# A change to a kernel

A Trainium2 kernel in Tile for eight cores. Each change is traced through the code before it is run; then its result is given, and at the end why.

## The reference

~~~python
import numpy as np
import jax
import jax.numpy as jnp
def _softmax(x, axis=-1):
    return jax.nn.softmax(x, axis=axis)
def _gelu(x):
    return jax.nn.gelu(x, approximate=True)
def _silu(x):
    return jax.nn.silu(x)
def _sigmoid(x):
    return jax.nn.sigmoid(x)
def _layernorm(x, axis=-1, eps=1e-5):
    m = jnp.mean(x, axis=axis, keepdims=True)
    v = jnp.var(x, axis=axis, keepdims=True)
    return (x - m) / jnp.sqrt(v + eps)
def _scatter_add(tgt, idx, src, axis=0):
    return tgt.at[idx].add(src)
def _segment_sum(src, seg, n):
    return jax.ops.segment_sum(src, seg, n)
kernel_name = 'mk_metaformer_d1_conv_nchw256_f18715'
def setup_float32(seed: int = 0):
    np.random.seed(seed)
    _w = jnp.asarray
    def _rec_inputs():
        import jax
        import jax.numpy as jnp
        _gk = jax.random.key(0)
        x = -0.000929 + 1 * jax.random.normal(jax.random.fold_in(_gk, 1), (1, 256, 64, 64), jnp.float32)
        return x
    x = _rec_inputs()
    def _L0_conv_setup():
        import jax, jax.numpy as jnp
        import numpy as np
        N_FEAT = 256
        NUM_HEADS = 8
        EPS = 1e-12
        def _l2norm(t):
            n = jnp.linalg.norm(t, axis=-1, keepdims=True)
            return t / jnp.maximum(n, EPS)
        key = jax.random.key(0)
        k1, k2, k3 = jax.random.split(key, 3)
        b, c, h, w = (1, N_FEAT, 64, 64)
        x = jax.random.normal(k1, (b, c, h, w), dtype=jnp.float32)
        w_qkv = jax.random.normal(k2, (3 * c, c), dtype=jnp.float32) * (1.0 / np.sqrt(c))
        w_proj = jax.random.normal(k3, (c, c), dtype=jnp.float32) * (1.0 / np.sqrt(c))
        temperature = jnp.ones((NUM_HEADS, 1, 1), dtype=jnp.float32)
        return {'x': x, 'w_qkv': w_qkv, 'w_proj': w_proj, 'temperature': temperature}
    _L0_conv_all = _L0_conv_setup()
    _L0_conv_in = {k: v for k, v in _L0_conv_all.items() if k in ('w_qkv', 'w_proj', 'temperature', )}
    del _L0_conv_all
    def _L0_ffn_setup():
        import jax, jax.numpy as jnp
        import numpy as np
        N_EXPERTS = 8
        TOP_K = 2
        key = jax.random.key(0)
        ks = jax.random.split(key, 5)
        B, T, C, E, H = (8, 2048, 256, 8, 682)
        scale = 1.0 / np.sqrt(C)
        return {'x': jax.random.normal(ks[0], (B, T, C), dtype=jnp.float32), 'router_w': jax.random.normal(ks[1], (E, C), dtype=jnp.float32) * scale, 'w1': jax.random.normal(ks[2], (E, H, C), dtype=jnp.float32) * scale, 'w2': jax.random.normal(ks[3], (E, C, H), dtype=jnp.float32) * (1.0 / np.sqrt(H)), 'w3': jax.random.normal(ks[4], (E, H, C), dtype=jnp.float32) * scale}
    _L0_ffn_all = _L0_ffn_setup()
    _L0_ffn_in = {k: v for k, v in _L0_ffn_all.items() if k in ('router_w', 'w1', 'w2', 'w3', )}
    del _L0_ffn_all
    return {
        "x": x,
        "L0_conv_w_qkv": _L0_conv_in["w_qkv"],
        "L0_conv_w_proj": _L0_conv_in["w_proj"],
        "L0_conv_temperature": _L0_conv_in["temperature"],
        "L0_ffn_router_w": _L0_ffn_in["router_w"],
        "L0_ffn_w1": _L0_ffn_in["w1"],
        "L0_ffn_w2": _L0_ffn_in["w2"],
        "L0_ffn_w3": _L0_ffn_in["w3"],
    }
def reference_float32(x, L0_conv_w_qkv, L0_conv_w_proj, L0_conv_temperature, L0_ffn_router_w, L0_ffn_w1, L0_ffn_w2, L0_ffn_w3):
    import jax
    import jax.numpy as jnp
    def _L0_conv_ref(x, w_qkv, w_proj, temperature):
        import jax, jax.numpy as jnp
        import numpy as np
        N_FEAT = 256
        NUM_HEADS = 8
        EPS = 1e-12
        def _l2norm(t):
            n = jnp.linalg.norm(t, axis=-1, keepdims=True)
            return t / jnp.maximum(n, EPS)
        b, c, h, w = x.shape
        heads = temperature.shape[0]
        d = c // heads
        hw = h * w
        xf = x.reshape(b, c, hw)
        qkv = jnp.einsum('oc,bcs->bos', w_qkv, xf)
        qkv = qkv.reshape(b, 3, heads, d, hw)
        q, k, v = (qkv[:, 0], qkv[:, 1], qkv[:, 2])
        q = jnp.swapaxes(q, -2, -1)
        k = jnp.swapaxes(k, -2, -1)
        v = jnp.swapaxes(v, -2, -1)
        q = _l2norm(q)
        k = _l2norm(k)
        attn = jnp.einsum('bhsd,bhtd->bhst', q, k) * temperature[None]
        attn = jax.nn.softmax(attn, axis=-1)
        out = jnp.einsum('bhst,bhtd->bhsd', attn, v)
        out = out.transpose(0, 2, 1, 3).reshape(b, c, h, w)
        out = jnp.einsum('oc,bchw->bohw', w_proj, out)
        return out
    def _L0_ffn_ref(x, router_w, w1, w2, w3):
        import jax, jax.numpy as jnp
        import numpy as np
        N_EXPERTS = 8
        TOP_K = 2
        B, T, C = x.shape
        flat = x.reshape(-1, C)
        logits = flat @ router_w.T
        probs = jax.nn.softmax(logits, axis=-1)
        topk_probs, topk_idx = jax.lax.top_k(probs, TOP_K)
        topk_probs = topk_probs / (jnp.sum(topk_probs, axis=-1, keepdims=True) + 1e-09)
        onehot = jax.nn.one_hot(topk_idx, N_EXPERTS, dtype=flat.dtype)
        gates = jnp.einsum('nk,nke->ne', topk_probs, onehot)
        h1 = jnp.einsum('nc,ehc->neh', flat, w1)
        h3 = jnp.einsum('nc,ehc->neh', flat, w3)
        h = jax.nn.silu(h1) * h3
        y = jnp.einsum('neh,ech->nec', h, w2)
        out = jnp.einsum('ne,nec->nc', gates, y)
        return out.reshape(B, T, C)
    def _gn(v, G=32, eps=1e-5):
        B_, C_, H_, W_ = v.shape
        g = v.reshape(B_, G, C_ // G, H_, W_)
        m = jnp.mean(g, axis=(2, 3, 4), keepdims=True)
        s = jnp.var(g, axis=(2, 3, 4), keepdims=True)
        return ((g - m) / jnp.sqrt(s + eps)).reshape(v.shape)
    def _ln_c(v, eps=1e-6):
        m = jnp.mean(v, axis=1, keepdims=True)
        s = jnp.var(v, axis=1, keepdims=True)
        return (v - m) / jnp.sqrt(s + eps)
    def _ln_t(v, eps=1e-5):
        m = jnp.mean(v, axis=-1, keepdims=True)
        s = jnp.var(v, axis=-1, keepdims=True)
        return (v - m) / jnp.sqrt(s + eps)
    def _to_tokens(v):
        B_, C_, H_, W_ = v.shape
        return v.reshape(B_, C_, H_ * W_).transpose(0, 2, 1)
    def _from_tokens(t, like):
        B_, C_, H_, W_ = like.shape
        return t.transpose(0, 2, 1).reshape(B_, C_, H_, W_)
    x = x + _L0_conv_ref(_ln_c(x), L0_conv_w_qkv, L0_conv_w_proj, L0_conv_temperature)
    t = _to_tokens(x)
    t = t + _L0_ffn_ref(_ln_t(t), L0_ffn_router_w, L0_ffn_w1, L0_ffn_w2, L0_ffn_w3)
    x = _from_tokens(t, x)
    return x
_drawn_inputs = setup_float32
def setup_float32(seed=0):
    import zlib
    import numpy as np
    out = dict(_drawn_inputs(seed))
    spreads = {'L0_conv_temperature': (1.0, 0.2)}
    factors = {}
    for name, (base, spread) in spreads.items():
        noise = np.random.default_rng([zlib.crc32(name.encode()), seed]).standard_normal(out[name].shape)
        drawn = base * np.exp(spread * noise) if base else spread * noise
        out[name] = jnp.asarray(drawn.astype(out[name].dtype))
    for name, factor in factors.items():
        out[name] = (out[name] * factor).astype(out[name].dtype)
    return out
def setup_inputs():
    return {k: jnp.asarray(v).astype(jnp.bfloat16) for k, v in setup_float32(0).items()}
def reference(**inputs):
    out = reference_float32(**{k: v.astype(jnp.float32) for k, v in inputs.items()})
    return jax.tree.map(lambda v: v.astype(jnp.bfloat16), out)
~~~

## The kernel

This version passes the check below. Parts that the changes do not touch are left out, as marked.

~~~python
import numpy as np
import concourse.bass as bass
import concourse.tile as tile
from concourse import mybir
from concourse.masks import make_identity
F32 = mybir.dt.float32
I32 = mybir.dt.int32
BF = mybir.dt.bfloat16
ALU = mybir.AluOpType
ACT = mybir.ActivationFunctionType
AX = mybir.AxisListType
ONE2 = float(np.frombuffer(np.uint32(0x3F803F80).tobytes(), np.float32)[0])
P = 128
C = 256
S = 4096
NT = S // P
D = 32
E = 8
H = 682
HP = 768
HT = HP // P
WF = 4 * HP + HT * C
TSAFE = 30.0
CAP = 64
GROUPS = [list(range(8))]
GT = 8
def input_shard_spec():
    return {}
def kernel(tc, ins, outs):
# ... lines 30 to 52 left out
    ):
        qx = big.tile([P, S], BF, name="qx")
        kx = big.tile([P, S], BF, name="kx")
        qkv = big.tile([P, NT, 161], BF, name="qkv")
        wmine = big.tile([P, WF], BF, name="wmine")
        xown = big.tile([P, 2, 16, D], BF, name="xown")
        wex = big.tile([P, E, WF], BF, name="wex")
        wq_nat = const.tile([96, C], BF, name="wq_nat")
        t_sb = const.tile([P, 1], BF, name="t_sb")
        tf = const.tile([P, 1], F32, name="tf")
        wp_nat = const.tile([P, 2, C], BF, name="wp_nat")
        tall = const.tile([1, E], BF, name="tall")
        flag = const.tile([1, 1], I32, name="flag")
        ovf = const.tile([1, 8], F32, name="ovf")
        ovr = const.tile([1, E, 8], F32, name="ovr")
        tri = const.tile([P, P], BF, name="tri")
        iota = const.tile([P, CAP], F32, name="iota")
        r_nat = const.tile([E, C], BF, name="r_nat")
        ident = const.tile([P, P], BF, name="ident")
        ident32 = const.tile([P, P], F32, name="ident32")
        wall = const.tile([P, 2, 97], BF, name="wall")
        onesc = const.tile([P, 1], BF, name="onesc")
        warm = const.tile([P, 512], BF, name="warm")
        dum = const.tile([P, 1], F32, name="dum")
        wpT = const.tile([P, 2, C], BF, name="wpT")
        rT = const.tile([P, 2, E], F32, name="rT")
        with tc.sbuf_pool(name="xp", bufs=1) as xp:
            x_sb = xp.tile([P, 2, S], BF, name="x_sb")
            xsq = xp.tile([P, 2, S], BF, name="xsq")
            w2n = xp.tile([P, 2, HP], BF, name="w2n")
            w3n = xp.tile([P, HT, C], BF, name="w3n")
            w1n = xp.tile([P, HT, C], BF, name="w1n")
# ... lines 85 to 93 left out
            HM = 5 * P
# ... lines 95 to 113 left out
            tabs = small.tile([1, 2], F32, name="tabs")
# ... lines 115 to 122 left out
            wps = ps_m.tile([P, 512], F32, name="m")
            for i in range(16):
                nc.tensor.matmul(wps[:], lhsT=warm[:, 0:P], rhs=warm[:], start=True, stop=True)
            wsum = small.tile([96, 1], F32, name="wsum")
            nc.vector.reduce_sum(wsum[:], wq_nat[:], axis=AX.X)
            wmean = small.tile([96, 1], F32, name="wmean")
            nc.vector.tensor_scalar(out=wmean[:], in0=wsum[:], scalar1=1.0 / C, scalar2=None, op0=ALU.mult)
            wcen = small.tile([96, C], BF, name="wcen")
            nc.vector.tensor_scalar(out=wcen[:], in0=wq_nat[:], scalar1=wmean[:], scalar2=None, op0=ALU.subtract)
            wtp = ps_av.tile([P, 2, 96], BF, name="wtp", tag="av")
# ... lines 133 to 140 left out
            def order_after(inst, before):
                tc.add_manual_dep(inst.ins, before.ins.name, mybir.DependencyInfo(mybir.DependencyClass.NoSync, mybir.DependencyReason.SCHED_ONLY), reason="engine order")
            xr = x_sb[:].rearrange("p k (h c j) -> p k j h c", j=16, h=2)
            xqr = xsq[:].rearrange("p k (h c j) -> p k j h c", j=16, h=2)
            def rsqrt(y, v, n, shape):
                sh = small.tile([P] + shape, I32, name="sh")
                nc.vector.tensor_scalar(out=sh[0:n], in0=v.bitcast(I32), scalar1=1, scalar2=None, op0=ALU.logical_shift_right)
                nc.vector.tensor_scalar(out=y.bitcast(I32), in0=sh[0:n], scalar1=-1.0, scalar2=1597463007.0, op0=ALU.mult, op1=ALU.add)
                yy = small.tile([P] + shape, F32, name="yy")
                for _ in range(2):
                    nc.vector.tensor_tensor(out=yy[0:n], in0=y, in1=y, op=ALU.mult)
                    nc.vector.scalar_tensor_tensor(out=yy[0:n], in0=yy[0:n], scalar=-0.5, in1=v, op0=ALU.mult, op1=ALU.mult)
                    nc.vector.scalar_tensor_tensor(out=y, in0=yy[0:n], scalar=1.5, in1=y, op0=ALU.add, op1=ALU.mult)
            def qkv_group(g, after=None):
                gp = [ps_h.tile([P, 4, P], F32, name="h")[:] for _ in range(2)]
                sqt = work.tile([P, GT, 2, 32], F32, name="sqt")
                n2 = small.tile([P, GT, 2], F32, name="n2")
                sm = small.tile([P, GT, 2], F32, name="sm")
# ... lines 159 to 171 left out
                m2 = small.tile([P, GT], F32, name="m2")
                nc.vector.tensor_tensor(out=m2[:], in0=sm[:, :, 0], in1=sm[:, :, 0], op=ALU.mult)
                var = small.tile([P, GT], F32, name="var")
                nc.vector.tensor_tensor(out=var[:], in0=sm[:, :, 1], in1=m2[:], op=ALU.subtract)
                nf = small.tile([P, GT, 3], F32, name="nf")
                nc.vector.tensor_scalar(out=nf[:, :, 2], in0=var[:], scalar1=0.0, scalar2=1e-6, op0=ALU.max, op1=ALU.add)
                nc.vector.scalar_tensor_tensor(out=nf[:, :, 0:2], in0=nf[:, :, 2:3].broadcast_to([P, GT, 2]), scalar=1e-24, in1=n2[:], op0=ALU.mult, op1=ALU.max)
                f = small.tile([P, GT, 3], F32, name="f")
                if g == 0:
                    rf = small.tile([P, GT, 3], F32, name="rf")
# ... lines 182 to 195 left out
                tk = (ps_av.tile([P, GT * P], BF, name="tk", tag="av") if g == 0 else ps_m.tile([P, GT * P], BF, name="m"))
                if g == 0:
                    tq = ps_m.tile([P, GT * P], BF, name="m")
# ... lines 199 to 210 left out
            def q_rows(g):
                c0 = g * GT * P
                tq = ps_m.tile([P, GT * P], BF, name="m")
                for i in range(GT):
                    nc.tensor.transpose(tq[:, i * P:(i + 1) * P], qkv[:, g * GT + i, 0:P], ident[:])
                nc.vector.tensor_scalar(out=qx[:, c0:c0 + GT * P], in0=tq[:], scalar1=tf[:], scalar2=None, op0=ALU.mult)
            def attention(j0, nr, hooks={}, split=(0, 0), guard=False):
                sc = nr * 256
                tb = max(1, 1024 // sc)
                qk_mm = []
                av = ps_av.tile([P, 2 * nr, 33], F32, name="av")
                def scores(t):
                    if t in hooks:
                        hooks[t](qk_mm)
                    sp = ps_s.tile([P, tb, sc], F32, name="sp")
                    for b in range(tb):
                        for h0 in range(0, sc, 512):
                            w = min(512, sc - h0)
                            o = j0 * 256 + h0
                            if guard:
                                r, pos = slice(0, 64), (0, 0)
                            elif split[0] <= t < split[1]:
                                p0 = 64 * (h0 // 512 % 2)
                                r, pos = slice(p0, p0 + 64), (p0, 0)
                            else:
                                r, pos = slice(0, P), (0, 0)
                            mm = nc.tensor.matmul(sp[:, b, h0:h0 + w], lhsT=kx[r, (t + b) * P:(t + b + 1) * P], rhs=qx[r, o:o + w], start=True, stop=True, tile_position=pos)
                        qk_mm.append(mm)
                    return sp
                ahead = [scores(0), scores(tb)]
                for t in range(0, NT, tb):
                    sp = ahead.pop(0)
                    pt = ptp.tile([P, tb, sc], BF, name="pt")
                    nc.scalar.activation(pt[:], sp[:], ACT.Exp, scale=1.0 if guard or split[0] <= t < split[1] else 0.5)
                    if t + 2 * tb < NT:
                        ahead.append(scores(t + 2 * tb))
                    for b in range(tb):
                        for s in range(2 * nr):
                            nc.tensor.matmul(av[:, s, :], lhsT=pt[:, b, s * P:(s + 1) * P], rhs=qkv[:, t + b, 128:161],
                                             start=(t + b == 0 and s == 0), stop=(t + b == NT - 1), skip_group_check=True)
                rc = small.tile([P, 2 * nr], F32, name="rc")
                nc.vector.reciprocal(rc[:], av[:, :, 32])
                a_sb = work.tile([P, 2, nr, D], BF, name="a_sb")
                for half in range(2):
                    nc.vector.tensor_tensor(
                        out=a_sb[:, half, :, :], in0=av[:].rearrange("p (j h) d -> p j h d", h=2)[:, :, half, 0:32],
                        in1=rc[:].rearrange("p (j h) -> p j h", h=2)[:, :, half].unsqueeze(2).broadcast_to([P, nr, 32]), op=ALU.mult)
                return a_sb
            def weights_prep():
                for k in range(2):
                    tp = ps_m.tile([P, 2, P], BF, name="m")
# ... lines 262 to 264 left out
                rn32 = small.tile([E, C], F32, name="rn32")
                nc.vector.tensor_copy(rn32[:], r_nat[:])
                rsum = small.tile([E, 1], F32, name="rsum")
                nc.vector.reduce_sum(rsum[:], rn32[:], axis=AX.X)
                nc.vector.tensor_scalar(out=rsum[:], in0=rsum[:], scalar1=1.0 / C, scalar2=None, op0=ALU.mult)
                nc.vector.tensor_scalar(out=rn32[:], in0=rn32[:], scalar1=rsum[:], scalar2=None, op0=ALU.subtract)
                tpr = ps_m.tile([P, 2, E], F32, name="m")
                for k in range(2):
                    nc.tensor.transpose(tpr[:, k, :], rn32[:, k * P:(k + 1) * P], ident32[0:E, 0:E])
                nc.vector.tensor_copy(rT[:], tpr[:])
                for wi, wn in enumerate((w1n, w3n)):
                    tp = ps_s.tile([P, 2 * HP], BF, name="sp")
                    for k in range(2):
                        for t in range(HT):
                            nc.tensor.transpose(tp[:, k * HP + t * P:k * HP + (t + 1) * P], wn[:, t, k * P:(k + 1) * P], ident[:])
                    o = wi * 2 * HP
                    if wi == 0:
                        nc.scalar.activation(wmine[:, o:o + 2 * HP], tp[:], ACT.Copy)
                    else:
                        nc.vector.tensor_copy(wmine[:, o:o + 2 * HP], tp[:])
                tp = ps_s.tile([P, 2 * HP], BF, name="sp")
                for t in range(HT):
                    for k in range(2):
                        nc.tensor.transpose(tp[:, t * C + k * P:t * C + (k + 1) * P], w2n[:, k, t * P:(t + 1) * P], ident[:])
                nc.vector.tensor_copy(wmine[:, 4 * HP:], tp[:])
                with tc.collective(replica_groups=GROUPS, shared_outs=[wex[:]], sems=1) as cc:
                    (sem,) = cc.sems
                    inc = cc.remote_dma_broadcast_einops(wex[:], wmine[:], remote_sem=sem, repeat="R p f -> S p R f")
                    cc.wait_inc(sem, inc, acquire=[wex[:]])
            qkv_group(0)
            weights_prep()
            prev = attention(0, 4, {1: lambda q: qkv_group(1, q[0]), 8: lambda q: qkv_group(2, q[4]), 16: lambda q: qkv_group(3, q[12])}, (0, NT))
            for g in range(1, NT // GT):
                q_rows(g)
        with tc.sbuf_pool(name="late", bufs=2) as late:
            def norm_route(pm, tag, lhs_a, lhs_x, n, x1name, dense=True):
                def pt_(shape, dt=F32):
                    return pm.tile(shape, dt, name="m", tag=tag)
                x1 = pt_([P, C])
                for k in range(2):
                    nc.tensor.matmul(x1[0:n, k * P:(k + 1) * P], lhsT=lhs_x(k), rhs=ident[:], start=(k == 0), stop=False, skip_group_check=True)
                for half in range(2):
                    nc.tensor.matmul(x1[0:n, :], lhsT=lhs_a(half), rhs=wpT[:, half, :], start=False, stop=(half == 1), skip_group_check=True)
                acc = late.tile([P, C], F32, name=x1name, bufs=4 if x1name == "acc4" else 1)
                nc.vector.tensor_copy(acc[0:n], x1[0:n, :])
                bs = small.tile([P, 6], F32, name="bs")
                nc.vector.bn_stats(bs[0:n], x1[0:n, :])
                tps = pt_([P, 2, P])
                for k in range(2):
                    nc.tensor.transpose(tps[:, k, 0:n], acc[0:n, k * P:(k + 1) * P], ident32[0:n, 0:n])
                tc32 = late.tile([P, 2, P], F32, name="tc32", bufs=1)
                nc.vector.tensor_copy(tc32[:, :, 0:n], tps[:, :, 0:n])
                mv = small.tile([P, 2], F32, name="mv")
                nc.vector.bn_aggr(mv[0:n], bs[0:n])
                ve = small.tile([P, 1], F32, name="ve")
                nc.vector.tensor_scalar(out=ve[0:n], in0=mv[0:n, 1:2], scalar1=1e-5, scalar2=None, op0=ALU.add)
                lg = pt_([P, E])
                for k in range(2):
                    nc.tensor.matmul(lg[0:n], lhsT=tc32[:, k, 0:n], rhs=rT[:, k, :], start=(k == 0), stop=(k == 1))
                l = small.tile([P, E], F32, name="l")
                nc.vector.tensor_copy(l[0:n], lg[0:n])
                mx = small.tile([P, 8], F32, name="mx")
                nc.vector.max(mx[0:n], l[0:n])
                if not dense:
                    mk = small.tile([P, E], BF, name="mk")
                    nc.vector.tensor_scalar(out=mk[0:n], in0=l[0:n], scalar1=mx[0:n, 1:2], scalar2=None, op0=ALU.is_ge)
                rs = small.tile([P, 1], F32, name="rs")
                rsqrt(rs[0:n], ve[0:n], n, [1])
                ls = small.tile([P, E], F32, name="ls")
                nc.vector.tensor_scalar(out=ls[0:n], in0=l[0:n], scalar1=mx[0:n, 0:1], scalar2=rs[0:n], op0=ALU.subtract, op1=ALU.mult)
                ex = small.tile([P, E], F32, name="ex")
                zz = small.tile([P, 1], F32, name="zz")
                nc.scalar.activation(ex[0:n], ls[0:n], ACT.Exp, accum_out=zz[0:n])
                if dense:
                    tt = late.tile([P, C], F32, name="tt", bufs=1)
                    nc.vector.tensor_scalar(out=tt[0:n], in0=acc[0:n], scalar1=mv[0:n, 0:1], scalar2=rs[0:n], op0=ALU.subtract, op1=ALU.mult)
                    tpb = pt_([P, 2, P])
                    for k in range(2):
                        nc.tensor.transpose(tpb[:, k, 0:n], tt[0:n, k * P:(k + 1) * P], ident32[0:n, 0:n])
                    tcb = late.tile([P, 2, P], BF, name="tcb")
                    nc.vector.tensor_copy(tcb[:, :, 0:n], tpb[:, :, 0:n])
                else:
                    tcb = late.tile([P, C], BF, name="ttb", bufs=4)
                    nc.vector.tensor_scalar(out=tcb[0:n], in0=acc[0:n], scalar1=mv[0:n, 0:1], scalar2=rs[0:n], op0=ALU.subtract, op1=ALU.mult)
                em = small.tile([P, E], F32, name="em")
                s2 = small.tile([P, 1], F32, name="s2")
                nc.vector.scalar_tensor_tensor(out=em[0:n], in0=l[0:n], scalar=mx[0:n, 1:2], in1=ex[0:n], op0=ALU.is_ge, op1=ALU.mult, accum_out=s2[0:n])
                den = small.tile([P, 1], F32, name="den")
                nc.vector.scalar_tensor_tensor(out=den[0:n], in0=zz[0:n], scalar=1e-9, in1=s2[0:n], op0=ALU.mult, op1=ALU.add)
                rd = small.tile([P, 1], F32, name="rd")
                nc.vector.reciprocal(rd[0:n], den[0:n])
                gt = small.tile([P, E], F32, name="gt")
                nc.vector.tensor_scalar(out=gt[0:n], in0=em[0:n], scalar1=rd[0:n], scalar2=None, op0=ALU.mult)
                if dense:
                    return acc, tcb, gt
                gb = small.tile([P, E], BF, name="gb", bufs=4)
                nc.vector.tensor_copy(gb[0:n], gt[0:n])
                return acc, tcb, gb, mk
            def route(c, a_sb):
                tok = slice(4 * c, 4 * c + 4)
                acc, ttb, gb, mk = norm_route(
                    ps_m, "m", lambda half: a_sb[:, half, :, :].rearrange("p j d -> p (j d)"),
                    lambda k: xown[:, k, tok, :].rearrange("p j d -> p (j d)"), P, "acc4", dense=False)
                ps = ps_m.tile([P, 2, E], F32, name="m")
                nc.tensor.matmul(ps[:, 0, :], lhsT=tri[:], rhs=mk[:], start=True, stop=True)
                nc.tensor.matmul(ps[0:1, 1, :], lhsT=onesc[:], rhs=mk[:], start=True, stop=True)
                pm = small.tile([P, E], F32, name="pm")
                nc.vector.scalar_tensor_tensor(out=pm[:], in0=ps[:, 0, :], scalar=1.0, in1=mk[:], op0=ALU.add, op1=ALU.mult)
                dm = late.tile([P, E, CAP], BF, name="dm")
                nc.vector.tensor_tensor(out=dm[:], in0=iota[:].unsqueeze(1).broadcast_to([P, E, CAP]), in1=pm[:].unsqueeze(2).broadcast_to([P, E, CAP]), op=ALU.is_equal)
                cm = small.tile([1, 1], F32, name="cm")
                nc.vector.tensor_reduce(out=cm[:], in_=ps[0:1, 1, :], axis=AX.X, op=ALU.max)
                nc.vector.tensor_scalar(out=ovf[:, c + 1:c + 2], in0=cm[:], scalar1=float(CAP), scalar2=None, op0=ALU.is_gt)
                return dict(c=c, acc=acc, ttb=ttb, gb=gb, dm=dm)
            def dispatch(st):
                dm, gb = st["dm"], st["gb"]
                pair = [dm[:, 2 * g:2 * g + 2, :].rearrange("p e c -> p (e c)") for g in range(E // 2)]
                xg = late.tile([P, 2, 2, 2, P], BF, name="xg", bufs=2)
                for g2 in range(2):
                    xp_ = ps_h.tile([P, 2, 2, P], F32, name="h")
                    for g in range(2):
                        for k in range(2):
                            nc.tensor.matmul(xp_[:, g, k, :], lhsT=st["ttb"][:, k * P:(k + 1) * P], rhs=pair[2 * g2 + g], start=True, stop=True)
                    nc.vector.tensor_copy(xg[:, g2], xp_[:])
                tp = ps_m.tile([P, E // 2, P], BF, name="m")
                for g in range(E // 2):
                    nc.tensor.transpose(tp[:, g, :], pair[g], ident[:])
                dt = late.tile([P, E // 2, P], BF, name="dt")
                nc.vector.tensor_copy(dt[:], tp[:])
                gp = ps_m.tile([P, E // 2, 2], F32, name="m")
                for g in range(E // 2):
                    nc.tensor.matmul(gp[:, g, :], lhsT=pair[g], rhs=gb[:, 2 * g:2 * g + 2], start=True, stop=True)
                gs = small.tile([P, E // 2], F32, name="gsl")
                for i in range(2):
                    pl = slice(i * CAP, (i + 1) * CAP)
                    nc.vector.tensor_scalar(out=gs[pl], in0=gp[pl, :, i], scalar1=0.5, scalar2=None, op0=ALU.mult)
                ysb = late.tile([P, E // 2, C], BF, name="ysb", bufs=1)
                st.update(xg=xg, dt=dt, gs=gs, ysb=ysb)
            def experts(st, wide, junk=None):
                gs, ysb, xg = st["gs"], st["ysb"], st["xg"]
                for g in range(E // 2):
                    hTs = []
                    for i in range(2):
                        e = 2 * g + i
                        hT = late.tile([P, HT, CAP], BF, name="hT", bufs=4)
                        hTs.append(hT)
                        for t0, nt, pool in ([(0, HT, ps_s)] if wide and i else [(0, 3, ps_h), (3, 3, ps_h)]):
                            if pool is ps_s:
                                hf = ps_s.tile([P, 2, 512], F32, name="sp")
                                hh = hf[:, :, 0:nt * CAP].rearrange("p a (i c) -> p a i c", i=nt)
                            else:
                                hh = ps_h.tile([P, 2, nt, CAP], F32, name="h")[:]
                            for a in range(2):
                                for t in range(nt):
                                    for k in range(2):
                                        o = (2 * a + k) * HP + (t0 + t) * P
                                        nc.tensor.matmul(hh[:, a, t, :], lhsT=wex[:, e, o:o + P], rhs=xg[:, g // 2, g % 2, k, i * CAP:(i + 1) * CAP], start=(k == 0), stop=(k == 1))
                            if wide:
                                for _ in range(nt // 3):
                                    nc.tensor.matmul(junk[:], lhsT=warm[:, 0:P], rhs=warm[:], start=True, stop=True)
                            th = late.tile([P, HT, CAP], F32, name="th")
                            nc.scalar.activation(th[:, 0:nt], hh[:, 0], ACT.Tanh, scale=0.5)
                            u = late.tile([P, HT, CAP], F32, name="u")
                            nc.vector.scalar_tensor_tensor(out=u[:, 0:nt], in0=th[:, 0:nt], scalar=1.0, in1=hh[:, 0], op0=ALU.add, op1=ALU.mult)
                            nc.vector.tensor_tensor(out=hT[:, t0:t0 + nt], in0=u[:, 0:nt], in1=hh[:, 1], op=ALU.mult)
                    y = ps_m.tile([P, C], F32, name="m")
                    for t in range(HT):
                        for i in range(2):
                            o = 4 * HP + t * C
                            nc.tensor.matmul(y[i * CAP:(i + 1) * CAP, :], lhsT=hTs[i][:, t, :], rhs=wex[:, 2 * g + i, o:o + C], start=(t == 0), stop=(t == HT - 1), tile_position=(0, i * CAP))
                    nc.vector.tensor_scalar(out=ysb[:, g, :], in0=y[:], scalar1=gs[:, g:g + 1], scalar2=None, op0=ALU.mult)
            def combine(st, last):
                o = ps_h.tile([P, 2, P], F32, name="h")
                for k in range(2):
                    cs = slice(k * P, (k + 1) * P)
                    nc.tensor.matmul(o[:, k, :], lhsT=st["acc"][:, cs], rhs=ident32[:], start=True, stop=False)
                    for g in range(E // 2):
                        nc.tensor.matmul(o[:, k, :], lhsT=st["ysb"][:, g, cs], rhs=st["dt"][:, g, :], start=False, stop=(g == E // 2 - 1))
                emit(4 * st["c"], 4, o, last)
            def emit(j0, nr, o, last=False):
                tok = slice(j0, j0 + nr)
                n = nr * D
                osb = late.tile([P, 2 * n], BF, name="osb")
                nc.vector.tensor_copy(osb[:], o[:].rearrange("p k t -> p (k t)"))
                recv = late.tile([P, E, 2 * n], BF, name="recv")
                with tc.collective(replica_groups=GROUPS, shared_outs=[recv[:]], sems=1) as cc:
                    (sem,) = cc.sems
                    inc = cc.remote_dma_broadcast_einops(recv[:], osb[:], remote_sem=sem, repeat="R p f -> S p R f")
                    cc.wait_inc(sem, inc, acquire=[recv[:]])
                fin = late.tile([P, 2, nr, E, D], BF, name="fin", bufs=1)
                rv = recv[:].rearrange("p r (k j d) -> p k j r d", k=2, j=nr)
                if last:
                    nc.vector.tensor_copy(fin[:, 0], rv[:, 0])
                    nc.sync.dma_start(out=ov[:, 0, tok, :], in_=fin[:, 0].rearrange("p j r d -> p j (r d)"))
                    nc.scalar.activation(fin[:, 1], rv[:, 1], ACT.Copy)
                    nc.scalar.dma_start(out=ov[:, 1, tok, :], in_=fin[:, 1].rearrange("p j r d -> p j (r d)"))
                else:
                    for k in range(2):
                        nc.gpsimd.tensor_copy(fin[:, k], rv[:, k])
                    nc.sync.dma_start(out=ov[:, :, tok, :], in_=fin[:].rearrange("p k j r d -> p k j (r d)"))
            def ffn(j0, nr, a_sb):
                tok = slice(j0, j0 + nr)
                n = nr * D
                acc, tcb, gt = norm_route(
                    ps_m, "m", lambda half: a_sb[:, half, :, :].rearrange("p j d -> p (j d)"),
                    lambda k: xown[:, k, tok, :].rearrange("p j d -> p (j d)"), n, "acc")
                ti = 2 if n > 64 else 3
                for e in range(E):
                    y = ps_m.tile([P, C], F32, name="m")
                    for t0 in range(0, HT, ti):
                        hh = ps_h.tile([P, 2, ti, n], F32, name="h")
                        for a in range(2):
                            for i in range(ti):
                                for k in range(2):
                                    o = (2 * a + k) * HP + (t0 + i) * P
                                    nc.tensor.matmul(hh[:, a, i, :], lhsT=wex[:, e, o:o + P], rhs=tcb[:, k, 0:n], start=(k == 0), stop=(k == 1))
                        th = late.tile([P, ti, n], F32, name="th")
                        nc.scalar.activation(th[:], hh[:, 0, :, :], ACT.Tanh, scale=0.5)
                        u = late.tile([P, ti, n], F32, name="u")
                        nc.vector.scalar_tensor_tensor(out=u[:], in0=th[:], scalar=1.0, in1=hh[:, 0, :, :], op0=ALU.add, op1=ALU.mult)
                        hT = late.tile([P, ti, n], BF, name="hT", bufs=4)
                        nc.vector.scalar_tensor_tensor(out=hT[:], in0=u[:], scalar=0.5, in1=hh[:, 1, :, :], op0=ALU.mult, op1=ALU.mult)
                        for i in range(ti):
                            o = 4 * HP + (t0 + i) * C
                            nc.tensor.matmul(y[0:n, :], lhsT=hT[:, i, :], rhs=wex[:, e, o:o + C], start=(t0 + i == 0), stop=(t0 + i == HT - 1))
                    nc.vector.scalar_tensor_tensor(out=acc[0:n], in0=y[0:n, :], scalar=gt[0:n, e:e + 1], in1=acc[0:n], op0=ALU.mult, op1=ALU.add)
                fo = ps_m.tile([P, 2, n], F32, name="m")
                for k in range(2):
                    nc.tensor.transpose(fo[:, k, :], acc[0:n, k * P:(k + 1) * P], ident32[0:n, 0:n])
                emit(j0, nr, fo)
            for c in range(4):
                st = route(c, prev)
                dispatch(st)
                if c < 3:
                    experts(st, False)
                    combine(st, False)
                    prev = attention(4 * c + 4, 4)
                else:
                    junk = ps_av.tile([P, 512], F32, name="junk", tag="av")
                    experts(st, True, junk)
# ... lines 505 to 508 left out
                    fsum = small.tile([1, 1], F32, name="fsum")
                    nc.vector.tensor_reduce(out=fsum[:], in_=ovr[:].rearrange("p r f -> p (r f)"), axis=AX.X, op=ALU.max)
                    nc.vector.tensor_copy(flag[:], fsum[:])
                    combine(st, True)
            unsafe = nc.values_load(flag[:, 0:1], min_val=0, max_val=1)
            with tc.If(unsafe > 0):
                mxs = const.tile([P, NT, 4], F32, name="mxs")
                for t in range(NT):
                    for b in range(4):
                        sp = ps_s.tile([P, 1024], F32, name="sp")
                        for h in range(2):
                            nc.tensor.matmul(sp[:, h * 512:(h + 1) * 512], lhsT=qx[0:64, t * P:(t + 1) * P], rhs=kx[0:64, b * 1024 + h * 512:b * 1024 + (h + 1) * 512], start=True, stop=True)
                        nc.vector.tensor_reduce(out=mxs[:, t, b:b + 1], in_=sp[:], axis=AX.X, op=ALU.max)
                mrow = const.tile([P, NT], F32, name="mrow")
                nc.vector.tensor_reduce(out=mrow[:], in_=mxs[:], axis=AX.X, op=ALU.max)
                mneg = const.tile([P, NT], BF, name="mneg")
                nc.vector.tensor_scalar(out=mneg[:], in0=mrow[:], scalar1=-1.0, scalar2=None, op0=ALU.mult)
                mt = ps_m.tile([P, P], BF, name="m")
                nc.tensor.transpose(mt[0:NT, :], mneg[:], ident[:])
                ms = const.tile([NT, P], BF, name="ms")
                nc.vector.tensor_copy(ms[:], mt[0:NT, :])
                nc.gpsimd.memset(kx[32:33, :].bitcast(F32), ONE2)
                for t in range(NT):
                    nc.sync.dma_start(out=qx[32:33, t * P:(t + 1) * P], in_=ms[t:t + 1, :])
                for j0 in range(0, 16, 4):
                    ffn(j0, 4, attention(j0, 4, guard=True))
~~~

## The check

Each version is built for the chip and then run in the instruction-level simulator with its race detector on. The run must end, and the outputs must be finite and agree with the reference within bounds. A version can fail by a data race, a semaphore race, a deadlock, NaN or inf, wrong values, a read of memory that it has not written, or a refusal by the build. The simulator fills memory that was never written with NaN and refuses most reads of bytes that still belong to an earlier tile. Tile gives a tile its slot at its first write; tiles of one tag take their slots in the order in which the code first writes them, while other ready work may be reordered; a deadlock over slots is found when the kernel is built.

## Change 1, to the kernel above

~~~diff
--- before.py
+++ after.py
@@ -297,21 +297,32 @@
             for g in range(1, NT // GT):
                 q_rows(g)
         with tc.sbuf_pool(name="late", bufs=2) as late:
-            def norm_route(pm, tag, lhs_a, lhs_x, n, x1name, dense=True):
+            def norm_route(pm, tag, lhs_a, lhs_x, n, x1name, dense=True, last=False):
                 def pt_(shape, dt=F32):
                     return pm.tile(shape, dt, name="m", tag=tag)
                 x1 = pt_([P, C])
                 for k in range(2):
-                    nc.tensor.matmul(x1[0:n, k * P:(k + 1) * P], lhsT=lhs_x(k), rhs=ident[:], start=(k == 0), stop=False, skip_group_check=True)
+                    mmx = nc.tensor.matmul(x1[0:n, k * P:(k + 1) * P], lhsT=lhs_x(k), rhs=ident[:], start=(k == 0), stop=False, skip_group_check=True)
                 for half in range(2):
-                    nc.tensor.matmul(x1[0:n, :], lhsT=lhs_a(half), rhs=wpT[:, half, :], start=False, stop=(half == 1), skip_group_check=True)
+                    mma = nc.tensor.matmul(x1[0:n, :], lhsT=lhs_a(half), rhs=wpT[:, half, :], start=False, stop=(half == 1), skip_group_check=True)
                 acc = late.tile([P, C], F32, name=x1name, bufs=4 if x1name == "acc4" else 1)
-                nc.vector.tensor_copy(acc[0:n], x1[0:n, :])
+                if last:
+                    jk = ps_s.tile([P, 512], F32, name="jk", tag="sp")
+                    def fill(cnt, before):
+                        for _ in range(cnt):
+                            order_after(nc.tensor.matmul(jk[:], lhsT=warm[:, 0:P], rhs=warm[:], start=True, stop=True), before)
+                    fill(3, mmx)
+                    fill(2, mma)
+                    nc.scalar.activation(acc[0:n], x1[0:n, :], ACT.Copy)
+                else:
+                    nc.vector.tensor_copy(acc[0:n], x1[0:n, :])
                 bs = small.tile([P, 6], F32, name="bs")
                 nc.vector.bn_stats(bs[0:n], x1[0:n, :])
                 tps = pt_([P, 2, P])
                 for k in range(2):
-                    nc.tensor.transpose(tps[:, k, 0:n], acc[0:n, k * P:(k + 1) * P], ident32[0:n, 0:n])
+                    mmt = nc.tensor.transpose(tps[:, k, 0:n], acc[0:n, k * P:(k + 1) * P], ident32[0:n, 0:n])
+                if last:
+                    fill(2, mmt)
                 tc32 = late.tile([P, 2, P], F32, name="tc32", bufs=1)
                 nc.vector.tensor_copy(tc32[:, :, 0:n], tps[:, :, 0:n])
                 mv = small.tile([P, 2], F32, name="mv")
@@ -320,7 +331,9 @@
                 nc.vector.tensor_scalar(out=ve[0:n], in0=mv[0:n, 1:2], scalar1=1e-5, scalar2=None, op0=ALU.add)
                 lg = pt_([P, E])
                 for k in range(2):
-                    nc.tensor.matmul(lg[0:n], lhsT=tc32[:, k, 0:n], rhs=rT[:, k, :], start=(k == 0), stop=(k == 1))
+                    mml = nc.tensor.matmul(lg[0:n], lhsT=tc32[:, k, 0:n], rhs=rT[:, k, :], start=(k == 0), stop=(k == 1))
+                if last:
+                    fill(3, mml)
                 l = small.tile([P, E], F32, name="l")
                 nc.vector.tensor_copy(l[0:n], lg[0:n])
                 mx = small.tile([P, 8], F32, name="mx")
@@ -360,11 +373,11 @@
                 gb = small.tile([P, E], BF, name="gb", bufs=4)
                 nc.vector.tensor_copy(gb[0:n], gt[0:n])
                 return acc, tcb, gb, mk
-            def route(c, a_sb):
+            def route(c, a_sb, last):
                 tok = slice(4 * c, 4 * c + 4)
                 acc, ttb, gb, mk = norm_route(
                     ps_m, "m", lambda half: a_sb[:, half, :, :].rearrange("p j d -> p (j d)"),
-                    lambda k: xown[:, k, tok, :].rearrange("p j d -> p (j d)"), P, "acc4", dense=False)
+                    lambda k: xown[:, k, tok, :].rearrange("p j d -> p (j d)"), P, "acc4", dense=False, last=last)
                 ps = ps_m.tile([P, 2, E], F32, name="m")
                 nc.tensor.matmul(ps[:, 0, :], lhsT=tri[:], rhs=mk[:], start=True, stop=True)
                 nc.tensor.matmul(ps[0:1, 1, :], lhsT=onesc[:], rhs=mk[:], start=True, stop=True)
@@ -376,7 +389,7 @@
                 nc.vector.tensor_reduce(out=cm[:], in_=ps[0:1, 1, :], axis=AX.X, op=ALU.max)
                 nc.vector.tensor_scalar(out=ovf[:, c + 1:c + 2], in0=cm[:], scalar1=float(CAP), scalar2=None, op0=ALU.is_gt)
                 return dict(c=c, acc=acc, ttb=ttb, gb=gb, dm=dm)
-            def dispatch(st):
+            def dispatch(st, last=False):
                 dm, gb = st["dm"], st["gb"]
                 pair = [dm[:, 2 * g:2 * g + 2, :].rearrange("p e c -> p (e c)") for g in range(E // 2)]
                 xg = late.tile([P, 2, 2, 2, P], BF, name="xg", bufs=2)
@@ -385,7 +398,10 @@
                     for g in range(2):
                         for k in range(2):
                             nc.tensor.matmul(xp_[:, g, k, :], lhsT=st["ttb"][:, k * P:(k + 1) * P], rhs=pair[2 * g2 + g], start=True, stop=True)
-                    nc.vector.tensor_copy(xg[:, g2], xp_[:])
+                    if last and g2:
+                        nc.scalar.activation(xg[:, g2], xp_[:], ACT.Copy)
+                    else:
+                        nc.vector.tensor_copy(xg[:, g2], xp_[:])
                 tp = ps_m.tile([P, E // 2, P], BF, name="m")
                 for g in range(E // 2):
                     nc.tensor.transpose(tp[:, g, :], pair[g], ident[:])
@@ -397,10 +413,16 @@
                 gs = small.tile([P, E // 2], F32, name="gsl")
                 for i in range(2):
                     pl = slice(i * CAP, (i + 1) * CAP)
-                    nc.vector.tensor_scalar(out=gs[pl], in0=gp[pl, :, i], scalar1=0.5, scalar2=None, op0=ALU.mult)
+                    nc.vector.tensor_scalar(out=gs[pl], in0=gp[pl, :, i], scalar1=1.0 if last else 0.5, scalar2=None, op0=ALU.mult)
                 ysb = late.tile([P, E // 2, C], BF, name="ysb", bufs=1)
                 st.update(xg=xg, dt=dt, gs=gs, ysb=ysb)
-            def experts(st, wide, junk=None):
+            def residual(st, o):
+                for k in range(2):
+                    nc.tensor.matmul(o[:, k * P:(k + 1) * P], lhsT=st["acc"][:, k * P:(k + 1) * P], rhs=ident32[:], start=(k == 0), stop=False, skip_group_check=True)
+            def gather(st, o, g):
+                for k in range(2):
+                    nc.tensor.matmul(o[:, k * P:(k + 1) * P], lhsT=st["ysb"][:, g, k * P:(k + 1) * P], rhs=st["dt"][:, g, :], start=False, stop=(g == E // 2 - 1), skip_group_check=True)
+            def experts(st, wide, avb=None):
                 gs, ysb, xg = st["gs"], st["ysb"], st["xg"]
                 for g in range(E // 2):
                     hTs = []
@@ -418,34 +440,48 @@
                                 for t in range(nt):
                                     for k in range(2):
                                         o = (2 * a + k) * HP + (t0 + t) * P
-                                        nc.tensor.matmul(hh[:, a, t, :], lhsT=wex[:, e, o:o + P], rhs=xg[:, g // 2, g % 2, k, i * CAP:(i + 1) * CAP], start=(k == 0), stop=(k == 1))
+                                        mm = nc.tensor.matmul(hh[:, a, t, :], lhsT=wex[:, e, o:o + P], rhs=xg[:, g // 2, g % 2, k, i * CAP:(i + 1) * CAP], start=(k == 0), stop=(k == 1))
                             if wide:
                                 for _ in range(nt // 3):
-                                    nc.tensor.matmul(junk[:], lhsT=warm[:, 0:P], rhs=warm[:], start=True, stop=True)
+                                    order_after(nc.tensor.matmul(avb[:, 256:512], lhsT=warm[:, 0:P], rhs=warm[:, 0:256], start=True, stop=True, skip_group_check=True), mm)
                             th = late.tile([P, HT, CAP], F32, name="th")
-                            nc.scalar.activation(th[:, 0:nt], hh[:, 0], ACT.Tanh, scale=0.5)
-                            u = late.tile([P, HT, CAP], F32, name="u")
-                            nc.vector.scalar_tensor_tensor(out=u[:, 0:nt], in0=th[:, 0:nt], scalar=1.0, in1=hh[:, 0], op0=ALU.add, op1=ALU.mult)
+                            if wide:
+                                nc.scalar.activation(th[:, 0:nt], hh[:, 0], ACT.Silu)
+                                u = th
+                            else:
+                                nc.scalar.activation(th[:, 0:nt], hh[:, 0], ACT.Tanh, scale=0.5)
+                                u = late.tile([P, HT, CAP], F32, name="u")
+                                nc.vector.scalar_tensor_tensor(out=u[:, 0:nt], in0=th[:, 0:nt], scalar=1.0, in1=hh[:, 0], op0=ALU.add, op1=ALU.mult)
                             nc.vector.tensor_tensor(out=hT[:, t0:t0 + nt], in0=u[:, 0:nt], in1=hh[:, 1], op=ALU.mult)
                     y = ps_m.tile([P, C], F32, name="m")
-                    for t in range(HT):
-                        for i in range(2):
+                    for t in reversed(range(HT)):
+                        for i in (1, 0):
                             o = 4 * HP + t * C
-                            nc.tensor.matmul(y[i * CAP:(i + 1) * CAP, :], lhsT=hTs[i][:, t, :], rhs=wex[:, 2 * g + i, o:o + C], start=(t == 0), stop=(t == HT - 1), tile_position=(0, i * CAP))
-                    nc.vector.tensor_scalar(out=ysb[:, g, :], in0=y[:], scalar1=gs[:, g:g + 1], scalar2=None, op0=ALU.mult)
-            def combine(st, last):
-                o = ps_h.tile([P, 2, P], F32, name="h")
-                for k in range(2):
-                    cs = slice(k * P, (k + 1) * P)
-                    nc.tensor.matmul(o[:, k, :], lhsT=st["acc"][:, cs], rhs=ident32[:], start=True, stop=False)
-                    for g in range(E // 2):
-                        nc.tensor.matmul(o[:, k, :], lhsT=st["ysb"][:, g, cs], rhs=st["dt"][:, g, :], start=False, stop=(g == E // 2 - 1))
-                emit(4 * st["c"], 4, o, last)
+                            nc.tensor.matmul(y[i * CAP:(i + 1) * CAP, :], lhsT=hTs[i][:, t, :], rhs=wex[:, 2 * g + i, o:o + C], start=(t == HT - 1), stop=(t == 0), tile_position=(0, i * CAP))
+                    if not wide:
+                        nc.vector.tensor_scalar(out=ysb[:, g, :], in0=y[:], scalar1=gs[:, g:g + 1], scalar2=None, op0=ALU.mult)
+                    else:
+                        nc.vector.tensor_scalar(out=ysb[:, g, 0:P], in0=y[:, 0:P], scalar1=gs[:, g:g + 1], scalar2=None, op0=ALU.mult)
+                        nc.scalar.activation(ysb[:, g, P:C], y[:, P:C], ACT.Copy, scale=gs[:, g:g + 1])
+                        if g > 0:
+                            gather(st, avb, g - 1)
+                if wide:
+                    gather(st, avb, E // 2 - 1)
+            def combine(st):
+                o = ps_h.tile([P, 2 * P], F32, name="h")
+                residual(st, o)
+                for g in range(E // 2):
+                    gather(st, o, g)
+                emit(4 * st["c"], 4, o[:].rearrange("p (k t) -> p k t", k=2))
             def emit(j0, nr, o, last=False):
                 tok = slice(j0, j0 + nr)
                 n = nr * D
                 osb = late.tile([P, 2 * n], BF, name="osb")
-                nc.vector.tensor_copy(osb[:], o[:].rearrange("p k t -> p (k t)"))
+                if last:
+                    nc.vector.tensor_copy(osb[:, 0:n], o[:, 0, :])
+                    nc.scalar.activation(osb[:, n:2 * n], o[:, 1, :], ACT.Copy)
+                else:
+                    nc.vector.tensor_copy(osb[:], o.rearrange("p k t -> p (k t)"))
                 recv = late.tile([P, E, 2 * n], BF, name="recv")
                 with tc.collective(replica_groups=GROUPS, shared_outs=[recv[:]], sems=1) as cc:
                     (sem,) = cc.sems
@@ -456,7 +492,8 @@
                 if last:
                     nc.vector.tensor_copy(fin[:, 0], rv[:, 0])
                     nc.sync.dma_start(out=ov[:, 0, tok, :], in_=fin[:, 0].rearrange("p j r d -> p j (r d)"))
-                    nc.scalar.activation(fin[:, 1], rv[:, 1], ACT.Copy)
+                    nc.vector.tensor_copy(fin[:, 1, 0:nr // 2], rv[:, 1, 0:nr // 2])
+                    nc.scalar.activation(fin[:, 1, nr // 2:], rv[:, 1, nr // 2:], ACT.Copy)
                     nc.scalar.dma_start(out=ov[:, 1, tok, :], in_=fin[:, 1].rearrange("p j r d -> p j (r d)"))
                 else:
                     for k in range(2):
@@ -491,17 +528,18 @@
                 fo = ps_m.tile([P, 2, n], F32, name="m")
                 for k in range(2):
                     nc.tensor.transpose(fo[:, k, :], acc[0:n, k * P:(k + 1) * P], ident32[0:n, 0:n])
-                emit(j0, nr, fo)
+                emit(j0, nr, fo[:])
             for c in range(4):
-                st = route(c, prev)
-                dispatch(st)
+                st = route(c, prev, c == 3)
+                dispatch(st, c == 3)
                 if c < 3:
                     experts(st, False)
-                    combine(st, False)
+                    combine(st)
                     prev = attention(4 * c + 4, 4)
                 else:
-                    junk = ps_av.tile([P, 512], F32, name="junk", tag="av")
-                    experts(st, True, junk)
+                    avb = ps_av.tile([P, 512], F32, name="avb", tag="av")
+                    residual(st, avb)
+                    experts(st, True, avb)
                     with tc.collective(replica_groups=GROUPS, shared_outs=[ovr[:]], sems=1) as cc:
                         (sem,) = cc.sems
                         inc = cc.remote_dma_broadcast_einops(ovr[:], ovf[:], remote_sem=sem, repeat="R p f -> S p R f")
@@ -509,7 +547,7 @@
                     fsum = small.tile([1, 1], F32, name="fsum")
                     nc.vector.tensor_reduce(out=fsum[:], in_=ovr[:].rearrange("p r f -> p (r f)"), axis=AX.X, op=ALU.max)
                     nc.vector.tensor_copy(flag[:], fsum[:])
-                    combine(st, True)
+                    emit(12, 4, avb[:, 0:256].rearrange("p (k t) -> p k t", k=2), True)
             unsafe = nc.values_load(flag[:, 0:1], min_val=0, max_val=1)
             with tc.If(unsafe > 0):
                 mxs = const.tile([P, NT, 4], F32, name="mxs")
~~~

### Trace

1. The diff, hunk by hunk.
   - `norm_route` gains `last`. It adds `jk` (`ps_s`, tag "sp"), `fill` matmuls behind `mmx`, `mma`, `mmt` and `mml`, and moves the `acc` copy to ScalarE.
   - `route` and `dispatch` pass `last`. The second `xg` copy goes to ScalarE, and the gate factor becomes 1.0.
   - `residual` and `gather` are new helpers that write columns 0:256 of a given PSUM tile.
   - `experts`: filler matmuls go to `avb[:, 256:512]` with an order edge; Silu replaces Tanh when wide; the `y` loops are reversed; `ysb` is split between VectorE and ScalarE; `gather` calls are interleaved.
   - `combine` uses `[P, 2 * P]` in `ps_h` and calls the helpers.
   - `emit` splits the `osb` and `fin` copies when `last`; `ffn` passes `fo[:]`.
   - The main loop replaces `junk` by `avb` (`ps_av`, tag "av", `[P, 512]` F32), seeds it by `residual`, and emits from `avb[:, 0:256]`.

2. `jk`: does its slot block anything? It is first written by the filler behind `mmx` and last written by `fill(3, mml)`. Everything those wait for (`acc`, `tps`, `tc32`, `lg`) uses `ps_m`, `late` and `small`, none of them tag "sp". The earlier "sp" tiles of attention 3 end at its Exp reads, before `prev` exists. The next "sp" tile is `hf` in the wide `experts`, after `mml`. No cycle follows. The tile is 2 KiB and fits a slot sized for `[P, 1024]` F32. `fill` writes the whole tile and nobody reads it.

3. Names and order edges. `order_after` is defined earlier in the same function body, and a `with` block opens no scope. `mmx`, `mma`, `mmt`, `mml` and `mm` are each bound by a loop before use. Every edge joins two TensorE instructions, later behind earlier, so it creates no backward dependency.

4. `acc` by ScalarE: `x1` is read by ScalarE and then by VectorE `bn_stats` in one bank. The Trainium skill's PSUM page says two engines on one bank × quadrant collide, reads against reads included. Tile serializes any same-bank pair of two engines within a tensor, which covers this pair. It also covers the split reads of `y` and the two `osb` reads of `avb`.

5. Arithmetic of the wide path. Before, `th = tanh(h1/2)` and `u = (th+1)*h1 = 2*silu(h1)`, corrected by 0.5 in `gs`. Now `th = silu(h1)` with factor 1.0, and both switches are tied to c == 3 (`last`, `wide`). The factors agree. `scale=gs[:, g:g + 1]` is a `[P, 1]` F32 per-partition pointer, which ACTIVATE takes. `Silu` is among the functions the Trainium skill lists.

6. `y` reversed: t runs 5, 4, …, 0 with `start` at t=5 and `stop` at t=0, i=1 then i=0. The two groups lie on partitions 64–127 and 0–63, so in different quadrants, and one start does not clear the other's bits. Both `hT` tiles are complete by then. This is only a permutation of the sum.

7. `combine` for c < 3: `o` is `[P, 256]` F32, 1 KiB in one bank. `residual` k=0 has start=True and clears the bank's bits. k=1 has start=False on columns 128:256, finds clear bits and overwrites. Each `gather` then adds to set bits. No other matmul writes this tile, so the result is `acc.T + Σ_g`, correct.

8. `avb` for c = 3: the same scheme, but the tile is shared. `avb` is 512 × 4 = 2048 bytes, one whole bank. `residual(st, avb)` leaves data in columns 0:256 with bits set. Then every block of `experts` issues

   `nc.tensor.matmul(avb[:, 256:512], lhsT=warm[:, 0:P], rhs=warm[:, 0:256], start=True, stop=True, skip_group_check=True)`

   Question: does start=True on columns 256:512 touch the state of columns 0:256? The Trainium skill's PSUM page states that a `first_mm` matmul clears the bits of the whole 2 KiB bank over the quadrants written, whichever bytes it writes, and leaves data alone. The filler writes 128 partitions, so all four quadrants. Columns 0:256 keep their data but lose their bits, and the next start=False write there overwrites.

9. The loop by hand, in code order, counting fillers. For each g: i=0 takes two blocks of nt=3, one filler each; i=1 takes one block of nt=6, two fillers. That is 4 fillers per g, 16 in all.
   - Before the loop: columns 0:256 = residual, bits set.
   - g=0: 4 fillers clear the bits. No gather, since `if g > 0`.
   - g=1: 4 fillers; then `gather(st, avb, 0)` with start=False finds clear bits and overwrites. The residual is gone; contents = G0.
   - g=2: 4 fillers clear; `gather(…, 1)` overwrites; contents = G1.
   - g=3: 4 fillers clear; `gather(…, 2)` overwrites; contents = G2.
   - After the loop: `gather(…, 3)` follows with no filler between and adds; contents = G2 + G3.

   The intended value is `acc.T + G0 + G1 + G2 + G3`.

10. Could reordering rescue it? Each filler carries an edge behind the `mm` of its expert block, so none can move ahead of expert matmuls, which depend on `xg`, hence on `ttb`, hence on `acc`. `residual` needs only `acc`, `ident32` and the free "av" slot, and stands first in code. `gather(0)` needs `ysb[:, 0]`, hence `y` of g=0, hence all hidden blocks of g=0, whose matmuls precede that group's fillers. The edges force fillers behind matmuls, not ahead of later work; a sum intact for all groups would need none to fall between `residual` and the last gather. Nothing in the printed code imposes that, and code order already breaks it. `skip_group_check=True` on both kinds of matmul makes a refusal over the open group unlikely.

11. Does the bad tile reach the output? `emit(12, 4, avb[:, 0:256]…, True)` copies it to `osb`, broadcasts it and writes `ov[:, :, 12:16]`. Only the `tc.If(unsafe > 0)` branch would rewrite it. `flag` is raised when a count exceeds `CAP` = 64 (128 tokens, two of eight experts, mean 32) or by a score test whose lines are left out. Neither appears to be the case for these inputs.

12. Remaining places. The split `fin` writes cover halves 0:2 and 2:4 of j, and the DMA reads both after they land. `o.rearrange` works on an AP because `fo[:]` and the rearranged views are passed. The "av" slot frees once `a_sb` is computed, before `route(3)`. All bytes read from `avb` have been written and are finite, so neither NaN nor an unwritten read arises.

13. Weighing: the one fault is the filler's start=True in the bank that holds the open accumulation. It raises no error; a quarter of the tokens would lose the residual stream and two of the four expert-pair sums. Those values would be finite and far from the reference. The forecast is wrong values.

Verdict before the run: it gives wrong values (chance of passing: 4 in 100).

### Result

The version gave wrong values.

~~~text
AssertionError: relative error 4.789229e-01 > 2e-2
assert 0.47892286607588785 < 0.02
~~~

## Trying a fix

Steps 8 and 9 found it. The relative error 0.4789 against the bound 2e-2 (printed as 0.02) fits the loss of the residual, G0 and G1: the `start=True` of the filler on `avb[:, 256:512]` clears the bits under the open sum in columns 0:256. A repair must stop those clears; `residual` already starts the bank.

~~~diff
--- before.py
+++ after.py
@@ -444,5 +444,5 @@
                             if wide:
                                 for _ in range(nt // 3):
-                                    order_after(nc.tensor.matmul(avb[:, 256:512], lhsT=warm[:, 0:P], rhs=warm[:, 0:256], start=True, stop=True, skip_group_check=True), mm)
+                                    order_after(nc.tensor.matmul(avb[:, 256:512], lhsT=warm[:, 0:P], rhs=warm[:, 0:256], start=False, stop=False, skip_group_check=True), mm)
                             th = late.tile([P, HT, CAP], F32, name="th")
                             if wide:
~~~

After `residual` with k=0 clears the bank once, the first of the 16 fillers finds clear bits in columns 256:512 and overwrites; the rest add there, and nobody reads them. Columns 0:256 keep their bits, so every `gather` adds. The PSUM space is unchanged. The risk is a second fault in the Silu or split-copy paths. Chance of passing: 90 in 100.

The patched version passed the check.

The run confirms that the 16 fillers no longer disturb the sum in columns 0:256 in the simulator; the patched version was not run on a chip. It cures the fault and gives up nothing of the change: fillers, order edges and the early residual stay. The printed code shows no other place to mend. `stop=False` was not tested apart from `start=False`, nor was any other hunk run alone, so none is proven by itself.

## Why change 1 failed

The deciding rule is the one that step 8 uses: on trn2 a matmul with `first_mm` clears the has_written bits of its whole 2 KiB bank on every quadrant it writes, and leaves the data. Before the change, `junk` was a tile of its own and the sum was built in `o` from `ps_h`, so no filler shared a bank with an open sum.

A chip would lose the same sums: this clearing was measured on trn2 silicon, with no error raised.

The trace in hindsight. Step 8 decided it, by asking whether `start=True` on columns 256:512 touches columns 0:256, and step 9 counted it out. Step 11 rested partly on left-out lines, since the score test behind `flag` is not printed; the wrong output makes it likely that the `tc.If` branch did not rewrite these tokens. Step 10's question, whether reordering could rescue it, is settled by the failing run: the sum was not rescued. The patched version differs only in the filler's flags, so its pass settles for the simulator the doubts on `jk`, Silu, the ScalarE copies and the reversed `y` loop, taken together.

To carry over. When a change puts filler or other matmuls into unused columns of a PSUM tile, check whether an accumulation is open in the same 2 KiB bank and quadrants: any `start=True` there clears its bits, though the columns are disjoint, and its next `start=False` matmul overwrites.
